# A change to a kernel

A Trainium2 kernel in raw Bass. Each change is traced through the code before it is run; then its result is given, and at the end why.

## The inputs

The reference program's inputs, by name, type and shape:

~~~text
x: float32 [1250, 512]
src: int32 [41250]
dst: int32 [41250]
edge_weight: float32 [41250]
L0_gnn_W1: float32 [512, 512]
L0_gnn_b1: float32 [512]
L0_gnn_W2: float32 [512, 512]
L0_gnn_b2: float32 [512]
L0_ffn_ln_scale: float32 [512]
L0_ffn_ln_bias: float32 [512]
L0_ffn_shared_in_w: float32 [2048, 512]
L0_ffn_shared_out_w: float32 [512, 1024]
L0_ffn_shared_out_b: float32 [512]
L0_ffn_expert_in_w: float32 [2048, 512]
L0_ffn_expert_out_weight: float32 [8, 512, 1024]
L0_ffn_expert_out_bias: float32 [8, 512]
L0_ffn_group_gate_w: float32 [2, 512]
L0_ffn_expert_gate_w: float32 [8, 512]
L0_ffn_group_bias: float32 [2]
L0_ffn_expert_bias: float32 [8]
~~~

## The kernel

This version passes the check below. Parts that the changes do not touch are left out, as marked.

~~~python
import concourse.bass as bass
from concourse import mybir
from contextlib import ExitStack
NODES, DIM, EDGES = 1250, 512, 41250
PT = 125
NT = NODES // PT
CT = DIM // 128
CH = 128
NCH = 324
CG = NCH // 3
DW = 16
NWIN = -(-NODES // DW)
DPAD = NWIN * DW
SLO = NODES // 2
HW2 = 313
SLP = 2 * HW2
KEYS = 2 * DW
NQ = 4
AHEAD = 2
NB = 4
HID = 1024
NE = 8
WS = 64.0
HS = 16.0
LNEPS = 1e-5
def gnn_ffn_kernel(nc, io, out, debug=None):
    f32, i32, i16 = mybir.dt.float32, mybir.dt.int32, mybir.dt.int16
    bf16, f16 = mybir.dt.bfloat16, mybir.dt.float16
    ALU = mybir.AluOpType
    ACT = mybir.ActivationFunctionType
    AX = mybir.AxisListType
    ds = bass.ds
    ctx = ExitStack()
    with ctx:
        size_of = {f32: 4, i32: 4, i16: 2, bf16: 2, f16: 2}
        base = 16512
        class Region:
            def __init__(self, start, size):
                self.at, self.end, self.start = start, start + size, start
            def __call__(self, name, shape, dt):
                n = size_of[dt]
                for s in shape[1:]:
                    n *= s
                t = nc.alloc_sbuf_tensor_at(name, shape, dt, offset=self.at)
                self.at += -(-n // 32) * 32
                assert self.at <= self.end, (name, self.at - self.start, self.end - self.start)
                return t
        def region(size):
            nonlocal base
            r = Region(base, size)
            base += size
            return r
        keep = region(20480 + 8704+256)
        slots = region(NE * 16384)
        share = region(40960)
        stage = region(212832 - base + 16512)
        def pb(name, banks=1, dt=f32):
            n = 512 * banks if dt == f32 else 1024 * banks
            return ctx.enter_context(nc.psum_tensor(name, [128, n], dt))
        def sem(name):
            return ctx.enter_context(nc.semaphore(name))
        x_sb = keep("x_sb", [PT, NT, DIM], f32)
        identf = keep("identf", [128, 128], f32)
        ident = keep("ident", [128, 128], f16)
        onesf = keep("onesf", [CG, NWIN], f32)
        AT_h = nc.alloc_sbuf_tensor_at("AT_h", [PT, NT, 2, DPAD], f16, offset=slots.start)
        AT_l = nc.alloc_sbuf_tensor_at("AT_l", [PT, NT, 2, DPAD], f16, offset=slots.start + NT * 2 * DPAD * 2)
        slots.at += NT * 2 * DPAD * 2 * 2
        e_src = share("e_src", [CH, NCH], i32)
        e_dst = share("e_dst", [CH, NCH], i32)
        e_w = share("e_w", [CH, NCH], f32)
        dst_c = share("dst_c", [CG, 3, CH], i32)
        slo_f = share("slo_f", [CH, NCH], f32)
        key_f = share("key_f", [CH, NCH], f32)
        wq = share("wq", [CH, NCH, NQ], bf16)
        scr0 = share("scr0", [CH, NCH], f32)
        scr1 = share("scr1", [CH, NCH], f32)
        oh_src = share("oh_src", [CH, NB * SLP], bf16)
        oh_key = share("oh_key", [CH, NB * 128], bf16)
        iota_s = share("iota_s", [CH, SLP], i16)
        iota_k = share("iota_k", [CH, NWIN * KEYS], i16)
        R = [share(f"R{i}", [128, SLP], f32) for i in range(2)]
        T = [slots(f"T{i}", [PT, 5 * 2 * KEYS], f32) for i in range(2)]
        comb = slots("comb", [128, 2 * KEYS], f32)
        tri = slots("tri", [128, 128], f32)
        dmm = slots("dmm", [CG, 6], f32)
        diag = slots("diag", [CG, 6, CG], f32)
        c_up = share("c_up", [NWIN, NCH], f32)
        c_dn = share("c_dn", [NWIN, NCH], f32)
        hit = slots("hit", [NWIN, NCH], f32)
        hit2 = slots("hit2", [NWIN, NCH], f32)
        wlim = slots("wlim", [NWIN, 2], f32)
        rcol = slots("rcol", [NWIN, 4], f32)
        pmark = keep("pmark", [1, 1], f32)
        amark = keep("amark", [1, 2], f32)
        scr_mark = keep("scr_mark", [1, 4], f32)
        rng = keep("rng", [1, NWIN * 4], i32)
        g_share = Region(share.start, 40960)
        xs = g_share("xs", [PT, NT, 2, DIM], f16)
        aggT = g_share("aggT", [128, CT, 2, NODES], f16)
        W = [slots(f"W{i}", [128, CT, 2, DIM], f16) for i in range(2)]
        xt = [slots(f"xt{i}", [PT, DIM], f32) for i in range(2)]
        raw = [stage(f"raw{i}", [128, 1024], f32) for i in range(2)]
        f_share = Region(share.start, 40960)
        zf = f_share("zf", [PT, NT, DIM], f32)
# ... lines 106 to 108 left out
        f_slots = Region(slots.start, NE * 16384)
# ... lines 110 to 136 left out
        e4 = [keep(f"e4_{i}", [PT, NT, 4], f32) for i in range(4)]
        r1 = [keep(f"r1_{i}", [PT, NT], f32) for i in range(5)]
        i4 = keep("i4", [PT, 4], f32)
        psR = [pb(f"psR{i}", 2) for i in range(2)]
        psT = [pb(f"psT{i}") for i in range(2)]
        psX = [pb(f"psX{i}") for i in range(2)]
        s_edge = [sem(f"s_edge{i}") for i in range(4)]
        s_const = sem("s_const")
        s_pc = sem("s_pc")
        s_vc = sem("s_vc")
# ... lines 147 to 151 left out
        oh_ready = sem("oh_ready")
        oh_free = sem("oh_free")
        r_full = sem("r_full")
        r_copied = sem("r_copied")
        t_full = sem("t_full")
        t_copied = sem("t_copied")
        at_hi = sem("at_hi")
        at_ready = sem("at_ready")
        s_dbg = sem("s_dbg")
        s_x = sem("s_x")
        s_bias = sem("s_bias")
        s_small = sem("s_small")
# ... lines 164 to 200 left out
        SPANS = [(0, 500), (500, 500), (1000, 250)]
        P_W, P_IN, P_OUT, P_EXP = 0, 4, 20, 24
        block = ctx.enter_context(nc.Block())
        @block.sync
        def _(sp):
            sp.dma_start(e_dst[:, :], io["e_dst"]).then_inc(s_edge[0], 16)
            sp.dma_start(dst_c[:, :, :], io["dst_c"]).then_inc(s_edge[1], 16)
            sp.dma_start(e_src[:, :], io["e_src"]).then_inc(s_edge[2], 16)
            sp.dma_start(e_w[:, :], io["e_w"]).then_inc(s_edge[3], 16)
            sp.dma_start(x_sb[:, :, :], io["x"]).then_inc(s_x, 16)
            for dst_t, name in ((b_bc[0], "b1"), (b_bc[1], "b2"), (gb10, "gb10")):
                sp.dma_start(dst_t[:, :], io[name].partition_broadcast(PT)).then_inc(s_small, 16)
            sp.dma_start(lnw[:, :, :], io["lnw"]).then_inc(s_small, 16)
            sp.dma_start(gate_raw[:, :, :], io["gate"]).then_inc(s_small, 16)
            def piece(i, p, src):
                if not isinstance(p, int) or p >= 2:
                    sp.wait_ge(w_lo, p - 1)
                sp.dma_start(raw[i][:, :], src).then_inc(s_w[i], 16)
            for p in range(P_EXP):
                name, q = ("gw", p) if p < P_IN else ("inw", p - P_IN) if p < P_OUT else ("outw", p - P_OUT)
                piece(p % 2, p, io[name][q])
            sp.wait_ge(w_lo, P_OUT + 1)
            sp.dma_start(bias9[:, :], io["bias9"]).then_inc(s_bias, 16)
            with sp.Fori(0, NE) as e:
                for q in range(4):
                    piece(q % 2, e * 4 + (P_EXP + q), io["expw"][ds(e, 1), q].rearrange("o p n -> (o p) n"))
            sp.wait_ge(s_final, NT)
            sp.dma_start(out.rearrange("(t p) n -> p t n", p=PT), x_sb[:, :, :]).then_inc(s_out, 16)
            sp.wait_ge(s_out, 16)
            if debug is not None:
                sp.wait_ge(at_ready, AHEAD + NWIN)
                sp.dma_start(debug["AT"][0], AT_h[:, :, :, :]).then_inc(s_dbg, 16)
                sp.dma_start(debug["AT"][1], AT_l[:, :, :, :]).then_inc(s_dbg, 16)
                sp.wait_ge(s_dbg, 32)
                sp.wait_ge(s_rng, 1)
                sp.dma_start(debug["rng"].rearrange("a (w k) -> a w k", k=4)[:, :, 0:3], rng[:, :].rearrange("a (w k) -> a w k", k=4)[:, :, 0:3]).then_inc(s_dbg, 16)
                sp.wait_ge(s_dbg, 48)
        @block.gpsimd
        def _(pool):
            g = nc.gpsimd
            g.memset(identf[:, :], 0.0).then_inc(s_pc, 1)
            g.memset(comb[:, :], 0.0).then_inc(s_pc, 1)
            g.memset(tri[:, :], 1.0).then_inc(s_pc, 1)
            g.memset(onesf[:, :], 1.0).then_inc(s_const, 1)
            pool.wait_ge(s_pc, 1)
            g.affine_select(out=identf[:, :], in_=identf[:, :], compare_op=ALU.not_equal, fill=1.0, base=0,
                            pattern=[[-1, 128]], channel_multiplier=1).then_inc(s_const, 1)
            pool.wait_ge(s_pc, 3)
            g.affine_select(out=tri[:, :], in_=tri[:, :], compare_op=ALU.is_gt, fill=0.0, base=0,
                            pattern=[[1, 128]], channel_multiplier=-1).then_inc(s_const, 1)
            g.iota(c_up[:, :], [[1, NCH]], base=1, channel_multiplier=0,
                   allow_small_or_imprecise_dtypes=True).then_inc(s_const, 1)
            g.iota(c_dn[:, :], [[-1, NCH]], base=NCH, channel_multiplier=0,
                   allow_small_or_imprecise_dtypes=True).then_inc(s_const, 1)
            g.iota(wlim[:, :], [[DW - 1, 2]], base=0, channel_multiplier=DW,
                   allow_small_or_imprecise_dtypes=True).then_inc(s_const, 1)
            g.iota(iota_s[:, :], [[1, SLP]], base=0, channel_multiplier=0,
                   allow_small_or_imprecise_dtypes=True).then_inc(s_const, 1)
            g.iota(iota_k[:, :], [[1, NWIN * KEYS]], base=0, channel_multiplier=0,
                   allow_small_or_imprecise_dtypes=True).then_inc(s_const, 1)
            g.iota(i4[:, :], [[-1, 4]], base=4, channel_multiplier=0,
                   allow_small_or_imprecise_dtypes=True).then_inc(s_const, 1)
            pool.wait_ge(s_pc, 2)
            cv = comb[:, :].rearrange("p (s m d) -> p m s d", s=2, m=2)
            n = 3
            for q in range(NQ):
                for s in range(2):
                    v = cv[:, 1 if q == NQ - 1 else 0, s, :]
                    last = g.affine_select(out=v, in_=v, compare_op=ALU.not_equal, fill=1.0,
                                           base=-(q * KEYS + s * DW), pattern=[[-1, DW]], channel_multiplier=1)
                    n += 1
                    last.then_inc(s_pc, 1)
                    pool.wait_ge(s_pc, n)
            g.tensor_copy(ident[:, :], identf[:, :]).then_inc(s_const, 1)
            def split(i, w):
                pool.wait_ge(t_copied, AHEAD + w + 1)
                src = T[i][:, :].rearrange("p (j m d) -> p j m d", m=2, d=DW)
                hi = AT_h[:, :, :, ds(w * DW, DW)]
                lo = AT_l[:, :, :, ds(w * DW, DW)]
                g.tensor_copy(hi, src).then_inc(at_hi, 1)
                pool.wait_ge(at_hi, w + 1)
                g.tensor_tensor(lo, src, hi, ALU.subtract).then_inc(at_ready, 1)
            g.memset(pmark[:, :], 0.0).then_inc(at_ready, AHEAD)
            split(0, 0)
            with pool.Fori(0, (NWIN - 1) // 2) as i:
                split(1, 2 * i + 1)
                split(0, 2 * i + 2)
        @block.vector
        def _(dve):
            v = nc.vector
            steps = [0]
            def link(ins):
                ins.then_inc(s_vc, 1)
                steps[0] += 1
                dve.wait_ge(s_vc, steps[0])
            def split_lo(i, p, dst):
                dve.wait_ge(w_hi, p + 1)
                v.scalar_tensor_tensor(dst[1], raw[i][:, :].rearrange("p (a n) -> p a n", a=dst[1].shape[1]), WS,
                                       dst[0], ALU.mult, ALU.subtract).then_inc(w_lo, 1)
            def rsqrt(vin, n, calls=[0]):
                vin.then_inc(s_sqin, 1)
                calls[0] += 1
                dve.wait_ge(s_sqin, calls[0])
                dve.wait_ge(s_sqout, calls[0])
                link(v.reciprocal(rx[:, 0:n], rw[:, 0:n]))
                link(v.tensor_tensor(rw[:, 0:n], rx[:, 0:n], rx[:, 0:n], ALU.mult))
                link(v.tensor_tensor(rw[:, 0:n], rw[:, 0:n], rv[:, 0:n], ALU.mult))
                link(v.tensor_scalar(rw[:, 0:n], rw[:, 0:n], -0.5, 1.5, ALU.mult, ALU.add))
                link(v.tensor_tensor(rx[:, 0:n], rx[:, 0:n], rw[:, 0:n], ALU.mult))
            def row_stats(src):
                for t in range(NT):
                    last = v.bn_stats(st6[:, t, :], src[:, t, :])
                link(last)
                for t in range(NT):
                    last = v.bn_aggr(mv[:, t, :], st6[:, t, :])
                link(last)
                rsqrt(v.tensor_scalar(rv[:, 0:NT], mv[:, :, 1], LNEPS, None, ALU.add), NT)
            dve.wait_ge(s_edge[1], 16)
            v.tensor_reduce(dmm[:, 0:3], dst_c[:, :, :], AX.X, ALU.min).then_inc(s_vc, 1)
            link(v.tensor_reduce(dmm[:, 3:6], dst_c[:, :, :], AX.X, ALU.max))
            steps[0] += 1
            dve.wait_ge(s_vc, steps[0])
            dve.wait_ge(s_const, 2)
            for k in range(6):
                v.tensor_scalar(diag[:, k, :], identf[0:CG, 0:CG], dmm[:, k:k + 1], None, ALU.mult).then_inc(s_dmm, 1)
            dve.wait_ge(s_edge[2], 16)
            dve.wait_ge(s_edge[0], 16)
            dlow, srcf, shi = scr0, scr1, slo_f
            v.tensor_single_scalar(dlow[:, :].bitcast(i32), e_dst[:, :], DW - 1, op=ALU.bitwise_and).then_inc(s_vc, 1)
            steps[0] += 1
            link(v.tensor_copy(srcf[:, :], e_src[:, :]))
# ... lines 332 to 335 left out
            dve.wait_ge(s_bc, 2)
            dve.wait_ge(s_const, 6)
            link(v.tensor_scalar(hit[:, :], psX[1][0:NWIN, 0:NCH], wlim[:, 0:1], None, ALU.is_ge))
            link(v.scalar_tensor_tensor(hit[:, :], psX[0][0:NWIN, 0:NCH], wlim[:, 1:2], hit[:, :], ALU.is_le, ALU.mult))
            v.tensor_tensor(hit2[:, :], hit[:, :], c_dn[:, :], ALU.mult).then_inc(s_vc, 1)
            steps[0] += 1
            link(v.tensor_tensor(hit[:, :], hit[:, :], c_up[:, :], ALU.mult))
            v.tensor_reduce(rcol[:, 0:1], hit2[:, :], AX.X, ALU.max).then_inc(s_vc, 1)
            steps[0] += 1
            link(v.tensor_reduce(rcol[:, 1:2], hit[:, :], AX.X, ALU.max))
            link(v.tensor_scalar(rcol[:, 2:3], rcol[:, 0:1], -1.0, float(NCH), ALU.mult, ALU.add))
            link(v.tensor_scalar(rcol[:, 2:3], rcol[:, 2:3], float(NCH - 3), None, ALU.min))
            link(v.tensor_tensor(rcol[:, 3:4], rcol[:, 1:2], rcol[:, 2:3], ALU.subtract))
            v.tensor_scalar(rcol[:, 3:4], rcol[:, 3:4], 3.0, None, ALU.max).then_inc(s_rcol, 1)
            dve.wait_ge(s_edge[3], 16)
            link(v.memset(wq[:, :, NQ - 1], 1.0))
            link(v.tensor_copy(wq[:, :, 0], e_w[:, :]))
            link(v.tensor_tensor(scr0[:, :], e_w[:, :], wq[:, :, 0], ALU.subtract))
            link(v.tensor_copy(wq[:, :, 1], scr0[:, :]))
            link(v.tensor_tensor(scr0[:, :], scr0[:, :], wq[:, :, 1], ALU.subtract))
            link(v.tensor_copy(wq[:, :, 2], scr0[:, :]))
            dve.wait_ge(s_rrow, 1)
            v.tensor_copy(rng[0:1, :].rearrange("p (w k) -> p k w", k=4)[:, 0:3, :],
                          psX[0][0:1, 0:3 * NWIN].rearrange("p (k w) -> p k w", k=3)).then_inc(s_rng, 1)
            dve.wait_ge(s_rng, 1)
            for p in range(P_IN):
# ... lines 362 to 366 left out
                                        ALU.subtract))
            link(v.memset(ones16[:, :], 1.0))
            dve.wait_ge(s_const, 10)
            v.memset(scr1[:, 0:1], 0.0).then_inc(oh_free, NB)
            with dve.Fori(0, NWIN) as w:
                c0 = dve.value_load(rng[0:1, ds(4 * w, 1)], min_val=0, max_val=NCH - 3)
                cnt = dve.value_load(rng[0:1, ds(4 * w + 1, 1)], min_val=3, max_val=NCH)
                n0 = dve.value_load(rng[0:1, ds(4 * w + 2, 1)], min_val=0, max_val=NCH * NWIN)
                with dve.Fori(0, cnt) as k:
                    c = dve.snap(c0 + k).with_bounds(min_val=0, max_val=NCH - 1)
                    slot = dve.snap((n0 + k) % NB, min_val=0, max_val=NB - 1)
                    dve.wait_ge(oh_free, n0 + k + 1)
                    v.tensor_scalar(oh_src[:, ds(slot * SLP, SLP)], iota_s[:, :], slo_f[:, ds(c, 1)], None,
                                    ALU.is_equal)
                    v.scalar_tensor_tensor(
                        oh_key[:, ds(slot * 128, 128)].rearrange("p (q k) -> p q k", q=NQ),
                        iota_k[:, ds(w * KEYS, KEYS)].unsqueeze(1).to_broadcast([CH, NQ, KEYS]),
                        key_f[:, ds(c, 1)],
                        wq[:, ds(c, 1), :].rearrange("p o q -> p (o q)").unsqueeze(2).to_broadcast([CH, NQ, KEYS]),
                        ALU.is_equal, ALU.mult).then_inc(oh_ready, 1)
            dve.wait_ge(s_x, 16)
            row_stats(x_sb)
            link(v.tensor_copy(rs[:, :], rx[:, 0:NT]))
# ... lines 390 to 398 left out
            def rows_lo(i, t, n):
                dve.wait_ge(xs_hi, n + 1)
                v.tensor_tensor(xs[:, ds(t, 1), 1, :].rearrange("p o n -> p (o n)"), xt[i][:, :],
                                xs[:, ds(t, 1), 0, :].rearrange("p o n -> p (o n)"), ALU.subtract).then_inc(xs_lo, 1)
            for t in range(NT):
                if t >= 2:
# ... lines 405 to 434 left out
            def in_piece(p):
                k, q = divmod(p - P_IN, 8)
                c, half = divmod(q, 2)
                wh = inW[1 - k][:, c:c + 1, :, half * 1024:half * 1024 + 1024]
                return wh[:, :, 0, :], wh[:, :, 1, :]
# ... lines 440 to 457 left out
            def flat_lo(t):
                dve.wait_ge(fl_hi, t + 1)
                v.tensor_tensor(flatT[:, :, 1, t * PT:(t + 1) * PT], vt[t % 2][:, :].rearrange("p (c n) -> p c n", c=CT),
                                flatT[:, :, 0, t * PT:(t + 1) * PT], ALU.subtract).then_inc(fl_lo, 1)
# ... lines 462 to 478 left out
            def wide(a):
                return a[:, :].unsqueeze(2).to_broadcast([PT, NT, 4])
# ... lines 481 to 495 left out
            def top(best, onehot):
                link(v.tensor_reduce(best[:, :], pr[:, :, :], AX.X, ALU.max))
                link(v.tensor_tensor(cand[:, :, :], pr[:, :, :], wide(best), ALU.is_equal))
                link(v.tensor_tensor(cand[:, :, :], cand[:, :, :], i4b, ALU.mult))
                link(v.tensor_reduce(den[:, :], cand[:, :, :], AX.X, ALU.max))
                link(v.tensor_tensor(onehot, cand[:, :, :], wide(den), ALU.is_equal))
# ... lines 502 to 539 left out
            def out_piece(slot, q):
                wh = outW[slot][:, 2 * q:2 * q + 2, :, :]
                return wh[:, :, 0, :], wh[:, :, 1, :]
# ... lines 543 to 554 left out
            def expert_tile(i, e, t, n):
                dve.wait_ge(out_full, 2 * NT + n + 1)
                dve.wait_ge(out_read, 2 * NT + n)
                xv = x_sb[:, ds(t, 1), :].rearrange("p o n -> p (o n)")
                return v.scalar_tensor_tensor(xv, psX[i][0:PT, :], comb8[:, ds(t, 1), ds(e, 1)].rearrange("p o n -> p (o n)"),
                                              xv, ALU.mult, ALU.add)
# ... lines 561 to 575 left out
        def _(pe):
            t = nc.tensor
            pe.wait_ge(s_dmm, 6)
            pe.wait_ge(s_const, 2)
            for k in range(6):
                last = t.matmul(psX[k // 3][0:NWIN, (k % 3) * CG:(k % 3 + 1) * CG], onesf[0:CG, 0:NWIN],
                                diag[:, k, :], start=True, stop=True)
                if k % 3 == 2:
                    last.then_inc(s_bc, 1)
            pe.wait_ge(s_rcol, 1)
            pe.wait_ge(s_const, 3)
            t.matmul(psX[0][0:1, 0:NWIN], rcol[:, 2:3], identf[0:NWIN, 0:NWIN], start=True, stop=True)
            t.matmul(psX[0][0:1, NWIN:2 * NWIN], rcol[:, 3:4], identf[0:NWIN, 0:NWIN], start=True, stop=True)
            t.matmul(psX[0][0:1, 2 * NWIN:3 * NWIN], rcol[:, 3:4], tri[0:NWIN, 0:NWIN], start=True,
                     stop=True).then_inc(s_rrow, 1)
            pe.wait_ge(s_rng, 1)
            pe.wait_ge(s_const, 10)
            def window(i, w):
                pe.wait_ge(r_copied, w + 1)
                cnt = pe.value_load(rng[0:1, ds(4 * w + 1, 1)], min_val=3, max_val=NCH)
                n0 = pe.value_load(rng[0:1, ds(4 * w + 2, 1)], min_val=0, max_val=NCH * NWIN)
                def step(k, start, stop):
                    slot = pe.snap((n0 + k) % NB, min_val=0, max_val=NB - 1)
                    pe.wait_ge(oh_ready, n0 + k + 1)
                    for h in range(2):
                        last = t.matmul(psR[i][:, h * 512:h * 512 + HW2], oh_key[:, ds(slot * 128, 128)],
                                        oh_src[:, ds(slot * SLP + h * HW2, HW2)], start=start, stop=stop)
                    last.then_inc(oh_free, 1)
                    return last
                step(0, True, False)
                with pe.Fori(1, cnt - 1) as k:
                    step(k, False, False)
                step(cnt - 1, False, True)
                t.matmul(psX[1][:, 0:1], ident[:, :], ident[:, 0:1], start=True, stop=True).then_inc(r_full, 1)
            def combine(i, w):
                pe.wait_ge(r_copied, AHEAD + w + 1)
                pe.wait_ge(t_copied, w + 1)
                for j in range(5):
                    last = t.matmul(psT[i][0:PT, j * 64:j * 64 + 64], R[i][:, j * PT:(j + 1) * PT], comb[:, :],
                                    start=True, stop=True)
                last.then_inc(t_full, 1)
            t.matmul(psX[1][:, 0:1], ident[:, :], ident[:, 0:1], start=True, stop=True).then_inc(t_full, AHEAD)
            window(0, 0)
            with pe.Fori(0, (NWIN - 1) // 2) as i:
                window(1, 2 * i + 1)
                combine(0, 2 * i)
                window(0, 2 * i + 2)
                combine(1, 2 * i + 1)
            combine(0, NWIN - 1)
            pe.wait_ge(at_ready, AHEAD + NWIN)
            with pe.Fori(0, NT) as j:
                for m in range(2):
                    for k in range(2 * NT):
                        A = (AT_h, AT_l)[k % 2]
                        last = t.matmul(psX[0][0:PT, ds(j + m * NT, 1)], A[:, k // 2, m, ds(j * PT, PT)],
                                        ones16[:, :], start=(k == 0), stop=(k == 2 * NT - 1))
            t.matmul(psX[1][:, 0:1], ident[:, :], ident[:, 0:1], start=True, stop=True).then_inc(s_deg, 1)
            def aggregate(layer):
                pe.wait_ge(xs_lo, (layer + 1) * NT)
# ... lines 635 to 745 left out
        def _(act):
            a = nc.scalar
            def split_hi(i, p, dst):
                act.wait_ge(s_w[i], (p // 2 + 1) * 16)
                a.activation(dst, raw[i][:, :].rearrange("p (a n) -> p a n", a=dst.shape[1]), ACT.Copy,
                             scale=WS).then_inc(w_hi, 1)
            for p in range(P_IN):
                split_hi(p % 2, p, W[p // 2][:, 2 * (p % 2):2 * (p % 2) + 2, 0, :])
            def evac_r(i, w):
                act.wait_ge(r_full, w + 1)
                act.wait_ge(t_full, w + 1)
                a.activation(R[i][:, :].rearrange("p (h s) -> p h s", h=2),
                             psR[i][:, :].rearrange("p (h s) -> p h s", h=2)[:, :, 0:HW2],
                             ACT.Copy).then_inc(r_copied, 1)
            def evac_t(i, w):
                act.wait_ge(t_full, AHEAD + w + 1)
                act.wait_ge(at_ready, w + 1)
                a.activation(T[i][:, :], psT[i][0:PT, 0:320], ACT.Copy).then_inc(t_copied, 1)
            act.wait_ge(s_const, 10)
            a.activation(amark[:, 0:1], ident[0:1, 0:1], ACT.Copy).then_inc(t_copied, AHEAD)
            a.activation(amark[:, 1:2], ident[0:1, 0:1], ACT.Copy).then_inc(r_copied, AHEAD)
            evac_r(0, 0)
            with act.Fori(0, (NWIN - 1) // 2) as i:
                evac_r(1, 2 * i + 1)
                evac_t(0, 2 * i)
                evac_r(0, 2 * i + 2)
                evac_t(1, 2 * i + 1)
            evac_t(0, NWIN - 1)
            def sqrt(n, calls):
                act.wait_ge(s_sqin, calls)
                a.activation(rw[:, 0:n], rv[:, 0:n], ACT.Sqrt).then_inc(s_sqout, 1)
            def rows_hi(layer):
                for t in range(NT):
                    act.wait_ge(xt_ready, layer * NT + t + 1)
                    a.activation(xs[:, t, 0, :], xt[t % 2][:, :], ACT.Copy).then_inc(xs_hi, 1)
            def agg_high(layer):
                for c in range(CT):
                    ps = agg_ps[c % 2]
                    act.wait_ge(agg_full, layer * CT + c + 1)
                    a.activation(aggT[:, c, 0, 0:1000].rearrange("p (a n) -> p a n", a=2),
                                 ps[0][:, :].rearrange("p (a n) -> p a n", a=2)[:, :, 0:500], ACT.Copy)
                    a.activation(aggT[:, c, 0, 1000:NODES], ps[1][:, 0:250], ACT.Copy).then_inc(agg_hi, 1)
            sqrt(NT, 1)
            sqrt(2 * NT, 2)
# ... lines 790 to 825 left out
            with act.Fori(0, NE // 2 - 1) as ep:
                for u in range(2):
                    act.wait_ge(out_full, ep * (2 * NT) + (2 * NT + (u + 1) * NT))
                    for q in range(4):
                        act.wait_ge(s_w[q % 2], ep * 64 + ((P_EXP + 8 + 4 * u + q) // 2 + 1) * 16)
                        a.activation(outW[1 + u][:, 2 * q:2 * q + 2, 0, :], raw[q % 2][:, :].rearrange("p (a n) -> p a n", a=2),
                                     ACT.Copy, scale=WS).then_inc(w_hi, 1)
_OUT_ROWS = NODES
DEBUG = False
def kernel(**inputs):
# ... lines 836 to 840 left out
    arrays, io = {}, {}
    def give(name, a):
        a = np.ascontiguousarray(a)
        arrays[f"in_{name}"] = a
        io[name] = nc.dram_tensor(f"in_{name}", a.shape, _mybir.dt.from_np(a.dtype), kind="ExternalInput").ap()
    def padded(a, fill):
        return np.concatenate([a, np.full(NCH * CH - EDGES, fill, a.dtype)])
    src, dst = padded(inputs["src"], 4000), padded(inputs["dst"], 2 * NODES)
    give("e_src", src.reshape(NCH, CH).T)
    give("e_dst", dst.reshape(NCH, CH).T)
    give("e_w", padded(inputs["edge_weight"], 0).reshape(NCH, CH).T)
    give("dst_c", dst.reshape(3, CG, CH).transpose(1, 0, 2))
    give("x", inputs["x"].reshape(NT, PT, DIM).transpose(1, 0, 2))
    give("b1", inputs["L0_gnn_b1"])
    give("b2", inputs["L0_gnn_b2"])
# ... lines 856 to 867 left out
    out = nc.dram_tensor("out_0_dram", (_OUT_ROWS, DIM), _mybir.dt.float32, kind="ExternalOutput").ap()
    dbg = None
    if DEBUG:
        at = nc.dram_tensor("dbg_AT", (2, PT, NT, 2, DPAD), _mybir.dt.float16, kind="ExternalOutput").ap()
        rg = nc.dram_tensor("dbg_rng", (1, NWIN * 4), _mybir.dt.int32, kind="ExternalOutput").ap()
# ... lines 873 to 877 left out
~~~

## The check

Each version is built for the chip and then run in the instruction-level simulator with its race detector on. The run must end, and the outputs must be finite and agree with the reference within bounds. A version can fail by a data race, a semaphore race, a deadlock, NaN or inf, wrong values, a read of memory that it has not written, or a refusal by the build. The simulator fills memory that was never written with NaN and refuses most reads of bytes that still belong to an earlier tile.

## Change 1, to the kernel above

~~~diff
--- before.py
+++ after.py
@@ -8,15 +8,20 @@
 CH = 128
 NCH = 324
 CG = NCH // 3
+GC = 3
+NG = NCH // GC
+NCP = NCH + GC
 DW = 16
 NWIN = -(-NODES // DW)
-DPAD = NWIN * DW
+DPAD = 1272
 SLO = NODES // 2
 HW2 = 313
 SLP = 2 * HW2
 KEYS = 2 * DW
 NQ = 4
 AHEAD = 2
+NOH = 9
+NKR = 3
 NB = 4
 HID = 1024
 NE = 8
@@ -50,7 +55,7 @@
             r = Region(base, size)
             base += size
             return r
-        keep = region(20480 + 8704+256)
+        keep = region(20480 + 8704 + 896)
         slots = region(NE * 16384)
         share = region(40960)
         stage = region(212832 - base + 16512)
@@ -66,40 +71,56 @@
         AT_h = nc.alloc_sbuf_tensor_at("AT_h", [PT, NT, 2, DPAD], f16, offset=slots.start)
         AT_l = nc.alloc_sbuf_tensor_at("AT_l", [PT, NT, 2, DPAD], f16, offset=slots.start + NT * 2 * DPAD * 2)
         slots.at += NT * 2 * DPAD * 2 * 2
-        e_src = share("e_src", [CH, NCH], i32)
-        e_dst = share("e_dst", [CH, NCH], i32)
-        e_w = share("e_w", [CH, NCH], f32)
-        dst_c = share("dst_c", [CG, 3, CH], i32)
-        slo_f = share("slo_f", [CH, NCH], f32)
-        key_f = share("key_f", [CH, NCH], f32)
-        wq = share("wq", [CH, NCH, NQ], bf16)
-        scr0 = share("scr0", [CH, NCH], f32)
-        scr1 = share("scr1", [CH, NCH], f32)
-        oh_src = share("oh_src", [CH, NB * SLP], bf16)
-        oh_key = share("oh_key", [CH, NB * 128], bf16)
+        prep = Region(share.at, 13000)
+        e_src = prep("e_src", [CH, NCP], i32)
+        e_dst = prep("e_dst", [CH, NCP], i32)
+        e_w = prep("e_w", [CH, NCP], f32)
+        scr0 = prep("scr0", [CH, NCP], f32)
+        scr1 = prep("scr1", [CH, NCP], f32)
+        c_up = prep("c_up", [NWIN, NCH], f32)
+        c_dn = prep("c_dn", [NWIN, NCH], f32)
+        oh_src = share("oh_src", [CH, NOH * SLP], bf16)
+        share.at = max(share.at, prep.at)
+        oh_key = share("oh_key", [CH, NKR * 4 * 128], bf16)
+        eq = share("eq", [CH, NKR, 4, KEYS], bf16)
+        key_g = share("key_g", [CH, NG, 4], f32)
+        slo_f = share("slo_f", [CH, NCP], f32)
+        key_f = share("key_f", [CH, NCP], f32)
+        wq = share("wq", [CH, NCP, NQ], bf16)
         iota_s = share("iota_s", [CH, SLP], i16)
         iota_k = share("iota_k", [CH, NWIN * KEYS], i16)
         R = [share(f"R{i}", [128, SLP], f32) for i in range(2)]
+        prep3 = Region(slots.at, 2560)
+        step_d = prep3("step_d", [CG, 3, CH], f32)
+        ends_f = prep3("ends_f", [1, 2, NG], f32)
         T = [slots(f"T{i}", [PT, 5 * 2 * KEYS], f32) for i in range(2)]
         comb = slots("comb", [128, 2 * KEYS], f32)
         tri = slots("tri", [128, 128], f32)
         dmm = slots("dmm", [CG, 6], f32)
+        dst_c = slots("dst_c", [CG, 3, CH + 1], i32)
+        viol = slots("viol", [CG, 2], f32)
+        vrow = slots("vrow", [1, 4], f32)
+        ones1 = slots("ones1", [1, 128], f32)
         diag = slots("diag", [CG, 6, CG], f32)
-        c_up = share("c_up", [NWIN, NCH], f32)
-        c_dn = share("c_dn", [NWIN, NCH], f32)
-        hit = slots("hit", [NWIN, NCH], f32)
-        hit2 = slots("hit2", [NWIN, NCH], f32)
+        prep2 = Region(slots.at, 4096)
+        hit = prep2("hit", [NWIN, NCH], f32)
+        hit2 = prep2("hit2", [NWIN, NCH], f32)
+        ends_i = prep2("ends_i", [1, 2, NG], i32)
+        base_f = prep2("base_f", [1, NG + 1], f32)
+        xt = [slots(f"xt{i}", [PT, DIM], f32) for i in range(2)]
         wlim = slots("wlim", [NWIN, 2], f32)
         rcol = slots("rcol", [NWIN, 4], f32)
+        marks = keep("marks", [1, 8], f32)
         pmark = keep("pmark", [1, 1], f32)
         amark = keep("amark", [1, 2], f32)
+        base_i = keep("base_i", [1, NG + 4], i32)
+        flag_i = keep("flag_i", [1, 1], i32)
         scr_mark = keep("scr_mark", [1, 4], f32)
         rng = keep("rng", [1, NWIN * 4], i32)
         g_share = Region(share.start, 40960)
         xs = g_share("xs", [PT, NT, 2, DIM], f16)
         aggT = g_share("aggT", [128, CT, 2, NODES], f16)
         W = [slots(f"W{i}", [128, CT, 2, DIM], f16) for i in range(2)]
-        xt = [slots(f"xt{i}", [PT, DIM], f32) for i in range(2)]
         raw = [stage(f"raw{i}", [128, 1024], f32) for i in range(2)]
         f_share = Region(share.start, 40960)
         zf = f_share("zf", [PT, NT, DIM], f32)
@@ -137,10 +158,11 @@
         e4 = [keep(f"e4_{i}", [PT, NT, 4], f32) for i in range(4)]
         r1 = [keep(f"r1_{i}", [PT, NT], f32) for i in range(5)]
         i4 = keep("i4", [PT, 4], f32)
+        print("SPACE", keep.end - keep.at, slots.end - slots.at, f_slots.end - f_slots.at, share.end-share.at, stage.end - stage.at)
         psR = [pb(f"psR{i}", 2) for i in range(2)]
         psT = [pb(f"psT{i}") for i in range(2)]
         psX = [pb(f"psX{i}") for i in range(2)]
-        s_edge = [sem(f"s_edge{i}") for i in range(4)]
+        s_edge = [sem(f"s_edge{i}") for i in range(5)]
         s_const = sem("s_const")
         s_pc = sem("s_pc")
         s_vc = sem("s_vc")
@@ -157,6 +179,21 @@
         t_copied = sem("t_copied")
         at_hi = sem("at_hi")
         at_ready = sem("at_ready")
+        s_viol = sem("s_viol")
+        s_flagps = sem("s_flagps")
+        g_start = sem("g_start")
+        s_base = sem("s_base")
+        s_bb = sem("s_bb")
+        s_flag = sem("s_flag")
+        g_oh = sem("g_oh")
+        g_eq = sem("g_eq")
+        g_q = sem("g_q")
+        g_sum = sem("g_sum")
+        g_rc = sem("g_rc")
+        g_comb = sem("g_comb")
+        g_hi = sem("g_hi")
+        g_lo = sem("g_lo")
+        g_zero = sem("g_zero")
         s_dbg = sem("s_dbg")
         s_x = sem("s_x")
         s_bias = sem("s_bias")
@@ -205,6 +242,7 @@
         def _(sp):
             sp.dma_start(e_dst[:, :], io["e_dst"]).then_inc(s_edge[0], 16)
             sp.dma_start(dst_c[:, :, :], io["dst_c"]).then_inc(s_edge[1], 16)
+            sp.dma_start(ends_i[:, :, :], io["ends"]).then_inc(s_edge[4], 16)
             sp.dma_start(e_src[:, :], io["e_src"]).then_inc(s_edge[2], 16)
             sp.dma_start(e_w[:, :], io["e_w"]).then_inc(s_edge[3], 16)
             sp.dma_start(x_sb[:, :, :], io["x"]).then_inc(s_x, 16)
@@ -272,19 +310,35 @@
                     last.then_inc(s_pc, 1)
                     pool.wait_ge(s_pc, n)
             g.tensor_copy(ident[:, :], identf[:, :]).then_inc(s_const, 1)
-            def split(i, w):
-                pool.wait_ge(t_copied, AHEAD + w + 1)
-                src = T[i][:, :].rearrange("p (j m d) -> p j m d", m=2, d=DW)
-                hi = AT_h[:, :, :, ds(w * DW, DW)]
-                lo = AT_l[:, :, :, ds(w * DW, DW)]
-                g.tensor_copy(hi, src).then_inc(at_hi, 1)
-                pool.wait_ge(at_hi, w + 1)
-                g.tensor_tensor(lo, src, hi, ALU.subtract).then_inc(at_ready, 1)
-            g.memset(pmark[:, :], 0.0).then_inc(at_ready, AHEAD)
-            split(0, 0)
-            with pool.Fori(0, (NWIN - 1) // 2) as i:
-                split(1, 2 * i + 1)
-                split(0, 2 * i + 2)
+            pool.wait_ge(s_flag, 1)
+            fast = pool.value_load(flag_i[0:1, 0:1])
+            with pool.If(fast > 0):
+                g.memset(AT_l[:, :, 1, :], 0.0).then_inc(g_zero, 1)
+                def keys(u, n):
+                    slot = u % NKR
+                    pool.wait_ge(g_eq, n + 1)
+                    pool.wait_ge(g_sum, n + 1)
+                    g.tensor_tensor(oh_key[:, slot * 512:(slot + 1) * 512].rearrange("p (c q k) -> p c q k", c=4, q=NQ),
+                                    eq[:, slot].unsqueeze(2).to_broadcast([CH, 4, NQ, KEYS]),
+                                    wq[:, ds(n * GC, 4), :].unsqueeze(3).to_broadcast([CH, 4, NQ, KEYS]),
+                                    ALU.mult).then_inc(g_q, 1)
+                with pool.Fori(0, NG // 6) as i:
+                    for u in range(6):
+                        keys(u, i * 6 + u)
+            with pool.Else():
+                def split(i, w):
+                    pool.wait_ge(t_copied, AHEAD + w + 1)
+                    src = T[i][:, :].rearrange("p (j m d) -> p j m d", m=2, d=DW)
+                    hi = AT_h[:, :, :, ds(w * DW, DW)]
+                    lo = AT_l[:, :, :, ds(w * DW, DW)]
+                    g.tensor_copy(hi, src).then_inc(at_hi, 1)
+                    pool.wait_ge(at_hi, w + 1)
+                    g.tensor_tensor(lo, src, hi, ALU.subtract).then_inc(at_ready, 1)
+                g.memset(pmark[:, :], 0.0).then_inc(at_ready, AHEAD)
+                split(0, 0)
+                with pool.Fori(0, (NWIN - 1) // 2) as i:
+                    split(1, 2 * i + 1)
+                    split(0, 2 * i + 2)
         @block.vector
         def _(dve):
             v = nc.vector
@@ -316,13 +370,28 @@
                 link(last)
                 rsqrt(v.tensor_scalar(rv[:, 0:NT], mv[:, :, 1], LNEPS, None, ALU.add), NT)
             dve.wait_ge(s_edge[1], 16)
-            v.tensor_reduce(dmm[:, 0:3], dst_c[:, :, :], AX.X, ALU.min).then_inc(s_vc, 1)
-            link(v.tensor_reduce(dmm[:, 3:6], dst_c[:, :, :], AX.X, ALU.max))
+            v.tensor_reduce(dmm[:, 0:3], dst_c[:, :, 0:CH], AX.X, ALU.min).then_inc(s_vc, 1)
+            link(v.tensor_reduce(dmm[:, 3:6], dst_c[:, :, 0:CH], AX.X, ALU.max))
             steps[0] += 1
             dve.wait_ge(s_vc, steps[0])
             dve.wait_ge(s_const, 2)
             for k in range(6):
                 v.tensor_scalar(diag[:, k, :], identf[0:CG, 0:CG], dmm[:, k:k + 1], None, ALU.mult).then_inc(s_dmm, 1)
+            link(v.tensor_tensor(step_d[:, :, :], dst_c[:, :, 1:CH + 1], dst_c[:, :, 0:CH], ALU.subtract))
+            link(v.tensor_reduce(viol[:, 0:1], step_d[:, :, :], AX.XY, ALU.min))
+            v.tensor_scalar(viol[:, 1:2], viol[:, 0:1], 0.0, None, ALU.is_lt).then_inc(s_viol, 1)
+            dve.wait_ge(s_edge[4], 16)
+            link(v.tensor_copy(ends_f[:, :, :], ends_i[:, :, :]))
+            link(v.memset(base_f[:, 0:1], 0.0))
+            link(v.memset(base_f[:, NG:NG + 1], float(NODES)))
+            link(v.tensor_scalar(base_f[:, 1:NG], ends_f[:, 0, 0:NG - 1], 1.0, None, ALU.add))
+            link(v.memset(ones1[:, :], 1.0))
+            v.tensor_copy(base_i[0:1, 0:NG], base_f[:, 0:NG]).then_inc(s_base, 1)
+            link(v.tensor_tensor(ends_f[:, 1, 0:NG - 1], ends_f[:, 0, 0:NG - 1], ends_f[:, 1, 0:NG - 1], ALU.is_ge))
+            link(v.tensor_tensor(ends_f[:, 0, :], base_f[:, 1:NG + 1], base_f[:, 0:NG], ALU.subtract))
+            link(v.tensor_reduce(vrow[:, 0:1], ends_f[:, 0, :], AX.X, ALU.max))
+            link(v.tensor_reduce(vrow[:, 1:2], ends_f[:, 1, 0:NG - 1], AX.X, ALU.max))
+            link(v.scalar_tensor_tensor(vrow[:, 2:3], vrow[:, 0:1], float(DW), vrow[:, 1:2], ALU.is_gt, ALU.add))
             dve.wait_ge(s_edge[2], 16)
             dve.wait_ge(s_edge[0], 16)
             dlow, srcf, shi = scr0, scr1, slo_f
@@ -354,6 +423,28 @@
             link(v.tensor_copy(wq[:, :, 1], scr0[:, :]))
             link(v.tensor_tensor(scr0[:, :], scr0[:, :], wq[:, :, 1], ALU.subtract))
             link(v.tensor_copy(wq[:, :, 2], scr0[:, :]))
+            dve.wait_ge(s_bb, 1)
+            bb = psX[1][:, 0:NG]
+            for part in range(2):
+                if part == 0:
+                    def cut(a):
+                        return a[:, 0:NCH].rearrange("p (g k) -> p g k", k=GC)
+                    kk, n = key_g[:, :, 0:GC], GC
+                else:
+                    def cut(a):
+                        return a[:, GC:NCP].rearrange("p (g k) -> p g k", k=GC)[:, :, 0:1]
+                    kk, n = key_g[:, :, GC:GC + 1], 1
+                rel = scr0[:, 0:NG * n].rearrange("p (g k) -> p g k", k=n)
+                fit = scr1[:, 0:NG * n].rearrange("p (g k) -> p g k", k=n)
+                link(v.tensor_tensor(rel, cut(e_dst), bb.unsqueeze(2).to_broadcast([CH, NG, n]), ALU.subtract))
+                link(v.tensor_scalar(fit, rel, 0.0, None, ALU.is_ge))
+                link(v.scalar_tensor_tensor(fit, rel, float(DW), fit, ALU.is_lt, ALU.mult))
+                link(v.tensor_scalar(kk, cut(e_src), float(SLO), float(DW), ALU.is_ge, ALU.mult))
+                link(v.tensor_tensor(kk, kk, rel, ALU.add))
+                link(v.scalar_tensor_tensor(kk, kk, 1.0, fit, ALU.add, ALU.mult))
+            dve.wait_ge(s_flagps, 1)
+            link(v.tensor_tensor(vrow[:, 3:4], psX[0][0:1, 500:501], vrow[:, 2:3], ALU.add))
+            link(v.tensor_scalar(flag_i[:, :], vrow[:, 3:4], 0.5, None, ALU.is_lt))
             dve.wait_ge(s_rrow, 1)
             v.tensor_copy(rng[0:1, :].rearrange("p (w k) -> p k w", k=4)[:, 0:3, :],
                           psX[0][0:1, 0:3 * NWIN].rearrange("p (k w) -> p k w", k=3)).then_inc(s_rng, 1)
@@ -368,22 +459,64 @@
             link(v.memset(ones16[:, :], 1.0))
             dve.wait_ge(s_const, 10)
             v.memset(scr1[:, 0:1], 0.0).then_inc(oh_free, NB)
-            with dve.Fori(0, NWIN) as w:
-                c0 = dve.value_load(rng[0:1, ds(4 * w, 1)], min_val=0, max_val=NCH - 3)
-                cnt = dve.value_load(rng[0:1, ds(4 * w + 1, 1)], min_val=3, max_val=NCH)
-                n0 = dve.value_load(rng[0:1, ds(4 * w + 2, 1)], min_val=0, max_val=NCH * NWIN)
-                with dve.Fori(0, cnt) as k:
-                    c = dve.snap(c0 + k).with_bounds(min_val=0, max_val=NCH - 1)
-                    slot = dve.snap((n0 + k) % NB, min_val=0, max_val=NB - 1)
-                    dve.wait_ge(oh_free, n0 + k + 1)
-                    v.tensor_scalar(oh_src[:, ds(slot * SLP, SLP)], iota_s[:, :], slo_f[:, ds(c, 1)], None,
-                                    ALU.is_equal)
-                    v.scalar_tensor_tensor(
-                        oh_key[:, ds(slot * 128, 128)].rearrange("p (q k) -> p q k", q=NQ),
-                        iota_k[:, ds(w * KEYS, KEYS)].unsqueeze(1).to_broadcast([CH, NQ, KEYS]),
-                        key_f[:, ds(c, 1)],
-                        wq[:, ds(c, 1), :].rearrange("p o q -> p (o q)").unsqueeze(2).to_broadcast([CH, NQ, KEYS]),
-                        ALU.is_equal, ALU.mult).then_inc(oh_ready, 1)
+            v.memset(marks[:, 0:1], 0.0).then_inc(g_lo, AHEAD)
+            v.memset(marks[:, 1:2], 0.0).then_inc(g_q, NKR)
+            v.memset(marks[:, 2:3], 0.0).then_inc(g_sum, NKR)
+            v.memset(marks[:, 3:4], 0.0).then_inc(g_rc, AHEAD)
+            v.memset(marks[:, 4:5], 0.0).then_inc(g_hi, 1)
+            v.memset(marks[:, 5:6], 0.0).then_inc(g_start, 1)
+            v.memset(scr1[:, 1:2], 0.0).then_inc(s_flag, 1)
+            fast = dve.value_load(flag_i[0:1, 0:1])
+            def source(slot, c):
+                v.tensor_scalar(oh_src[:, slot * SLP:(slot + 1) * SLP], iota_s[:, :], slo_f[:, ds(c, 1)], None,
+                                ALU.is_equal).then_inc(g_oh, 1)
+            def group(u, n):
+                dve.wait_ge(g_sum, n + 2)
+                for k in range(1, GC + 1):
+                    source((u * GC + k) % NOH, n * GC + k)
+                dve.wait_ge(g_q, n + 1)
+                v.tensor_tensor(eq[:, u % NKR], iota_k[:, 1:KEYS + 1].unsqueeze(1).to_broadcast([CH, 4, KEYS]),
+                                key_g[:, ds(n, 1), :].rearrange("p o c -> p (o c)").unsqueeze(2).to_broadcast(
+                                    [CH, 4, KEYS]), ALU.is_equal).then_inc(g_eq, 1)
+            def low(i, n, b):
+                dve.wait_ge(g_hi, n + 2)
+                dve.wait_ge(g_lo, n + AHEAD)
+                v.tensor_tensor(AT_l[:, :, 0, ds(b, DW)],
+                                psT[i][0:PT, 0:320].rearrange("p (j m d) -> p m j d", m=2, d=DW)[:, 0],
+                                AT_h[:, :, 0, ds(b, DW)], ALU.subtract).then_inc(g_lo, 1)
+            def base(eng, n):
+                return eng.value_load(base_i[0:1, ds(n, 1)]).with_bounds(min_val=0, max_val=NODES)
+            with dve.If(fast > 0):
+                dve.wait_ge(g_start, 1)
+                source(0, 0)
+                for n in range(3):
+                    group(n, n)
+                with dve.Fori(0, (NG - 6) // 6) as i:
+                    for u in range(6):
+                        group(u + 3, i * 6 + (u + 3))
+                        low(u % 2, i * 6 + u, base(dve, i * 6 + u))
+                for n in range(NG - 3, NG):
+                    group(n, n)
+                    low((n - 3) % 2, n - 3, base(dve, n - 3))
+                for n in range(NG - 3, NG):
+                    low(n % 2, n, base(dve, n))
+            with dve.Else():
+                with dve.Fori(0, NWIN) as w:
+                    c0 = dve.value_load(rng[0:1, ds(4 * w, 1)], min_val=0, max_val=NCH - 3)
+                    cnt = dve.value_load(rng[0:1, ds(4 * w + 1, 1)], min_val=3, max_val=NCH)
+                    n0 = dve.value_load(rng[0:1, ds(4 * w + 2, 1)], min_val=0, max_val=NCH * NWIN)
+                    with dve.Fori(0, cnt) as k:
+                        c = dve.snap(c0 + k).with_bounds(min_val=0, max_val=NCH - 1)
+                        slot = dve.snap((n0 + k) % NB, min_val=0, max_val=NB - 1)
+                        dve.wait_ge(oh_free, n0 + k + 1)
+                        v.tensor_scalar(oh_src[:, ds(slot * SLP, SLP)], iota_s[:, :], slo_f[:, ds(c, 1)], None,
+                                        ALU.is_equal)
+                        v.scalar_tensor_tensor(
+                            oh_key[:, ds(slot * 128, 128)].rearrange("p (q k) -> p q k", q=NQ),
+                            iota_k[:, ds(w * KEYS, KEYS)].unsqueeze(1).to_broadcast([CH, NQ, KEYS]),
+                            key_f[:, ds(c, 1)],
+                            wq[:, ds(c, 1), :].rearrange("p o q -> p (o q)").unsqueeze(2).to_broadcast([CH, NQ, KEYS]),
+                            ALU.is_equal, ALU.mult).then_inc(oh_ready, 1)
             dve.wait_ge(s_x, 16)
             row_stats(x_sb)
             link(v.tensor_copy(rs[:, :], rx[:, 0:NT]))
@@ -582,7 +715,11 @@
                                 diag[:, k, :], start=True, stop=True)
                 if k % 3 == 2:
                     last.then_inc(s_bc, 1)
+            pe.wait_ge(s_viol, 1)
+            t.matmul(psX[0][0:1, 500:501], viol[:, 1:2], onesf[0:CG, 0:1], start=True, stop=True).then_inc(s_flagps, 1)
             pe.wait_ge(s_rcol, 1)
+            pe.wait_ge(s_base, 1)
+            t.matmul(psX[1][:, 0:NG], ones1[:, :], base_f[:, 0:NG], start=True, stop=True).then_inc(s_bb, 1)
             pe.wait_ge(s_const, 3)
             t.matmul(psX[0][0:1, 0:NWIN], rcol[:, 2:3], identf[0:NWIN, 0:NWIN], start=True, stop=True)
             t.matmul(psX[0][0:1, NWIN:2 * NWIN], rcol[:, 3:4], identf[0:NWIN, 0:NWIN], start=True, stop=True)
@@ -614,15 +751,49 @@
                     last = t.matmul(psT[i][0:PT, j * 64:j * 64 + 64], R[i][:, j * PT:(j + 1) * PT], comb[:, :],
                                     start=True, stop=True)
                 last.then_inc(t_full, 1)
-            t.matmul(psX[1][:, 0:1], ident[:, :], ident[:, 0:1], start=True, stop=True).then_inc(t_full, AHEAD)
-            window(0, 0)
-            with pe.Fori(0, (NWIN - 1) // 2) as i:
-                window(1, 2 * i + 1)
-                combine(0, 2 * i)
-                window(0, 2 * i + 2)
-                combine(1, 2 * i + 1)
-            combine(0, NWIN - 1)
-            pe.wait_ge(at_ready, AHEAD + NWIN)
+            pe.wait_ge(s_flag, 1)
+            fast = pe.value_load(flag_i[0:1, 0:1])
+            def sums(u, n):
+                pe.wait_ge(g_oh, n * GC + (GC + 1))
+                pe.wait_ge(g_q, n + (NKR + 1))
+                pe.wait_ge(g_rc, n + 1)
+                for k in range(GC + 1):
+                    c = (u * GC + k) % NOH
+                    for h in range(2):
+                        last = t.matmul(psR[u % 2][:, h * 512:h * 512 + HW2],
+                                        oh_key[:, (u % NKR) * 512 + k * 128:(u % NKR) * 512 + (k + 1) * 128],
+                                        oh_src[:, c * SLP + h * HW2:c * SLP + (h + 1) * HW2], start=(k == 0),
+                                        stop=(k == GC))
+                last.then_inc(g_sum, 1)
+            def parts(i, n):
+                pe.wait_ge(g_rc, n + (AHEAD + 1))
+                pe.wait_ge(g_lo, n + 1)
+                for j in range(5):
+                    last = t.matmul(psT[i][0:PT, j * 64:j * 64 + 64], R[i][:, j * PT:(j + 1) * PT], comb[:, :],
+                                    start=True, stop=True)
+                last.then_inc(g_comb, 1)
+            with pe.If(fast > 0):
+                sums(0, 0)
+                with pe.Fori(0, (NG - 6) // 6) as i:
+                    for u in range(6):
+                        sums(u + 1, i * 6 + (u + 1))
+                        parts(u % 2, i * 6 + u)
+                for n in range(NG - 6, NG - 1):
+                    sums(n + 1, n + 1)
+                    parts(n % 2, n)
+                parts(1, NG - 1)
+                pe.wait_ge(g_lo, AHEAD + NG)
+                pe.wait_ge(g_zero, 1)
+            with pe.Else():
+                t.matmul(psX[1][:, 0:1], ident[:, :], ident[:, 0:1], start=True, stop=True).then_inc(t_full, AHEAD)
+                window(0, 0)
+                with pe.Fori(0, (NWIN - 1) // 2) as i:
+                    window(1, 2 * i + 1)
+                    combine(0, 2 * i)
+                    window(0, 2 * i + 2)
+                    combine(1, 2 * i + 1)
+                combine(0, NWIN - 1)
+                pe.wait_ge(at_ready, AHEAD + NWIN)
             with pe.Fori(0, NT) as j:
                 for m in range(2):
                     for k in range(2 * NT):
@@ -761,16 +932,41 @@
                 act.wait_ge(t_full, AHEAD + w + 1)
                 act.wait_ge(at_ready, w + 1)
                 a.activation(T[i][:, :], psT[i][0:PT, 0:320], ACT.Copy).then_inc(t_copied, 1)
-            act.wait_ge(s_const, 10)
-            a.activation(amark[:, 0:1], ident[0:1, 0:1], ACT.Copy).then_inc(t_copied, AHEAD)
-            a.activation(amark[:, 1:2], ident[0:1, 0:1], ACT.Copy).then_inc(r_copied, AHEAD)
-            evac_r(0, 0)
-            with act.Fori(0, (NWIN - 1) // 2) as i:
-                evac_r(1, 2 * i + 1)
-                evac_t(0, 2 * i)
-                evac_r(0, 2 * i + 2)
-                evac_t(1, 2 * i + 1)
-            evac_t(0, NWIN - 1)
+            act.wait_ge(s_flag, 1)
+            fast = act.value_load(flag_i[0:1, 0:1])
+            def copy_sums(i, n):
+                act.wait_ge(g_sum, n + (NKR + 1))
+                a.activation(R[i][:, :].rearrange("p (h s) -> p h s", h=2),
+                             psR[i][:, :].rearrange("p (h s) -> p h s", h=2)[:, :, 0:HW2],
+                             ACT.Copy).then_inc(g_rc, 1)
+            def high(i, n, b):
+                act.wait_ge(g_comb, n + 1)
+                act.wait_ge(g_hi, n + 1)
+                a.activation(AT_h[:, :, :, ds(b, DW)], psT[i][0:PT, 0:320].rearrange("p (j m d) -> p j m d", m=2, d=DW),
+                             ACT.Copy).then_inc(g_hi, 1)
+            def act_base(n):
+                return act.value_load(base_i[0:1, ds(n, 1)]).with_bounds(min_val=0, max_val=NODES)
+            with act.If(fast > 0):
+                copy_sums(0, 0)
+                with act.Fori(0, (NG - 6) // 6) as i:
+                    for u in range(6):
+                        copy_sums((u + 1) % 2, i * 6 + (u + 1))
+                        high(u % 2, i * 6 + u, act_base(i * 6 + u))
+                for n in range(NG - 6, NG - 1):
+                    copy_sums((n + 1) % 2, n + 1)
+                    high(n % 2, n, act_base(n))
+                high(1, NG - 1, act_base(NG - 1))
+            with act.Else():
+                act.wait_ge(s_const, 10)
+                a.activation(amark[:, 0:1], ident[0:1, 0:1], ACT.Copy).then_inc(t_copied, AHEAD)
+                a.activation(amark[:, 1:2], ident[0:1, 0:1], ACT.Copy).then_inc(r_copied, AHEAD)
+                evac_r(0, 0)
+                with act.Fori(0, (NWIN - 1) // 2) as i:
+                    evac_r(1, 2 * i + 1)
+                    evac_t(0, 2 * i)
+                    evac_r(0, 2 * i + 2)
+                    evac_t(1, 2 * i + 1)
+                evac_t(0, NWIN - 1)
             def sqrt(n, calls):
                 act.wait_ge(s_sqin, calls)
                 a.activation(rw[:, 0:n], rv[:, 0:n], ACT.Sqrt).then_inc(s_sqout, 1)
@@ -844,12 +1040,15 @@
         arrays[f"in_{name}"] = a
         io[name] = nc.dram_tensor(f"in_{name}", a.shape, _mybir.dt.from_np(a.dtype), kind="ExternalInput").ap()
     def padded(a, fill):
-        return np.concatenate([a, np.full(NCH * CH - EDGES, fill, a.dtype)])
+        return np.concatenate([a, np.full(NCP * CH - EDGES, fill, a.dtype)])
     src, dst = padded(inputs["src"], 4000), padded(inputs["dst"], 2 * NODES)
-    give("e_src", src.reshape(NCH, CH).T)
-    give("e_dst", dst.reshape(NCH, CH).T)
-    give("e_w", padded(inputs["edge_weight"], 0).reshape(NCH, CH).T)
-    give("dst_c", dst.reshape(3, CG, CH).transpose(1, 0, 2))
+    give("e_src", src.reshape(NCP, CH).T)
+    give("e_dst", dst.reshape(NCP, CH).T)
+    give("e_w", padded(inputs["edge_weight"], 0).reshape(NCP, CH).T)
+    by_chunk = np.concatenate([dst.reshape(NCP, CH)[:NCH], dst.reshape(NCP, CH)[1:NCH + 1, :1]], axis=1)
+    give("dst_c", by_chunk.reshape(3, CG, CH + 1).transpose(1, 0, 2))
+    by_group = dst.reshape(NCP // GC, GC, CH)
+    give("ends", np.stack([by_group[:NG, GC - 1, CH - 1], by_group[1:NG + 1, 0, CH - 1]])[None])
     give("x", inputs["x"].reshape(NT, PT, DIM).transpose(1, 0, 2))
     give("b1", inputs["L0_gnn_b1"])
     give("b2", inputs["L0_gnn_b2"])
~~~

### Trace

1. The diff, in order.
- Constants: GC=3, NG=108, NCP=327, DPAD=1272, NOH=9, NKR=3.
- Memory: `keep` grows by 640 bytes. `prep` lies under `oh_src`, `prep3` under `T`, `prep2` under `xt`. New buffers include `eq`, `key_g`, `base_i`, `flag_i` and `marks`.
- Semaphores: a fifth `s_edge`, `s_viol`, `s_flagps`, `s_base`, `s_bb`, `s_flag`, and the `g_*` family.
- Sync queue: a DMA into `ends_i`.
- Pool: an `If` with `keys` and the zeroing of `AT_l` plane 1; the old `split` goes under `Else`.
- Vector: violation test, bases, `key_g`, flag, then `group` and `low`, or the old loop.
- Tensor: two small matmuls into `psX`, then `sums` and `parts`, or the old loop.
- Scalar: `copy_sums` and `high`, or the old loop.
- Host: padding to NCP chunks, wider `dst_c`, new `ends`.

2. Space in `slots` (131072 bytes). AT takes 2·10·2·1272·2 = 101760. T adds 2560, comb 256, tri 512, dmm 32, dst_c 1568, viol 32, vrow 32, ones1 512, diag 2592, xt 4096, wlim 32, rcol 32 and W 16384. The sum is 130400, which leaves 672. `prep2` holds 1312+1312+864+448 = 3936 of 4096. `prep3` holds 1536+864 = 2400 of 2560. `prep` needs 9184 of 13000. `share` ends near 33504 of 40960. `keep` gains 512 bytes of buffers for 640 bytes of room. `stage` loses 640 bytes; its remaining contents are not printed, so its total cannot be formed.

3. Aliases. Does `oh_src` destroy live preparation data? Its fast-path writes are issued on the Vector queue after the Vector reads of `e_src`, `e_dst`, `scr0` and `c_up`, and the linked chain ends before `s_flag`. `T` is written only under `Else`, after `s_flag`, when `step_d` and `ends_f` are finished. `base_f` is read by the Tensor matmul that raises `s_bb`, and Vector waits for that before it reaches `xt`. These overlaps are safe.

4. Host shapes and ranges. 327·128 = 41856 padded edges make 109 groups, so `by_group[1:109]` exists. `wq[:, ds(n*GC,4)]` ends at 325 ≤ 327 for n=107. Chunk 324 is the largest given to `source`. A base is at most 1250, and 1250+16 = 1266 ≤ 1272. The indices are in range.

5. Ring counts on the fast path. `group(n)` waits `g_sum >= n+2`. The marks gave 3, so this means sums up to n-2 are done. Source slot (3n+3)%9 held chunk 3n-6, last used by sums n-2, which is covered. `eq` reuse waits `g_q >= n+1`, meaning keys n-3 are done. `oh_key` reuse waits `g_sum >= n+1`, meaning sums n-3 are done. Six bodies advance 18 chunks, and 18%9 = 0, so static slots stay consistent.

6. Trip counts and progress. Vector performs groups 0–2, then 17·6 gives groups 3–104 with lows 0–101, then groups 105–107 with lows 102–104, then lows 105–107. Tensor performs sums 0–102 and parts 0–101 before its tail; Scalar matches with copies and highs; Pool performs 18·6 = 108 keys. At the start, `group(2)` needs `g_sum` = 4, which sums 0 supplies after four sources and keys 0. In the middle, group n+3 needs sums n+1, which precede parts n on Tensor and need only lows far behind. No cycle appears.

7. PSUM reuse. `parts(n+2)` waits `g_lo >= n+3`. Low n makes `g_lo` 2+n+1 = n+3, so `psT` has been read. `low(n)` waits `g_hi >= n+2`, so Scalar has left that bank before Vector reads it. `copy_sums(n+1)` overwrites `R` only after sums n+1, which follow parts n-1 on Tensor. The Trainium skill's TensorE page states that matmuls start and end in program order, so that is ordered.

8. Is `AT_h` protected while `low` reads it? `high(n)` writes 16 columns at `b_n`; `low(n)` reads `AT_h[:, :, 0, ds(b, DW)]` at the same base. `base_f[1:NG]` is the last destination of the previous group plus one, so bases need not be 16 apart. With 384 edges per group and about 33 per node, the stride is about 11 or 12. Take b_n = 100 and b_{n+1} = 112: `low(n)` reads columns 100–115, and `high(n+1)` writes 112–127. Columns 112–115 are shared.

9. What could order `high(n+1)` after `low(n)`? `high(n+1)` waits `g_comb >= n+2`, so parts n+1 is done. Parts n+1 waited `g_lo >= n+2`, which proves 2+n increments, so only lows up to n-1. Its other wait, `g_hi >= n+2`, is satisfied by `high(n)`, Scalar's own work and the same count that releases `low(n)`. Preceding Scalar work is `copy_sums(n+2)`, which depends on group n+2, and Vector issues that before `low(n-1)`. With n=0: after `high(0)`, `g_hi` is 2; `low(0)` is released, while `high(1)` needs `g_comb` 2, and of `g_lo` parts 1 needs only 2, already given by the mark. Nothing orders the Scalar write against the Vector read. The affected low columns are later overwritten by `low(n+1)`, so final values may survive, but the access pair is a race. It requires `fast > 0`, meaning sorted destinations and strides of at most 16; the input data is not printed.

10. Preparation accesses to `psX[0]`, taken on either path. Tensor runs `t.matmul(psX[0][0:1, 500:501], viol...)` after `s_viol`. Of Tensor's work Vector waits only for `s_bc >= 2` before reading `psX[0][0:NWIN, 0:NCH]` for `hit`. `psX[0]` is one 512-float bank, and partition 0 is common to both. `s_flagps` is waited much later. The Trainium skill's PSUM page says that a Tensor write and a Vector access to one bank and quadrant collide even at different columns.

11. The second such pair. Vector reads `psX[0][0:1, 500:501]` after `s_flagps`, while the three row matmuls may be writing columns 0–236 of that bank; `s_rrow` is waited only afterwards. The Vector work between makes actual overlap unlikely in both cases, but no semaphore orders them. The bytes are disjoint, so this depends on bank-level detection.

12. Remaining checks. The flag is written and linked before `s_flag`. `AT_l` plane 1 is zeroed and waited through `g_zero`; plane 0 is completed through `g_lo` 2+108. Mark increments precede `s_flag`, hence the Pool and Scalar increments. `bb` is the only PSUM operand of its instruction. Lines of `aggregate` are partly left out; nothing is assumed there.

13. Weighing: deadlock, space and uninitialized reads find no printed support. The unordered `psX[0]` bank pairs are met first if disjoint columns count. On the fast path, overlapping `AT_h` bytes between `high(n+1)` and `low(n)` are a direct data race. The forecast is a data race; the doubt is which branch the data takes and how strictly banks are checked.

Verdict before the run: it fails with a data race (chance of passing: 21 in 100).

### Result

The version failed with a data race.

~~~text
PsumBankConflict: PSUM bank conflict (core 0): DVE READ(psX0) and the earlier PE WRITE(psX0) both use PSUM bank 6, partitions 0-31, and nothing orders them: the earlier instruction is PE instruction #7 and engine DVE is only synchronized with PE instructions through #6.
Prior Instruction I-2201 :  PE Matmult wait:S[s_viol]>=1 out=[dt.float32@psX0_set+500:[[512, 1], [1, 1]]] in=[dt.float32@onesf_52_set:[[79, 108], [1, 1]], dt.float32@viol_81_set+1:[[2, 108], [1, 1]]] start_tensor_calc=True stop_tensor_calc=True tile_size=(128, 32) tile_position=(0, 0)  update:S[s_flagps]++1
Current Instruction I-509 : DVE TensorScalarPtr wait:S[s_vc]>=21 out=[dt.float32@hit_85_set:[[324, 79], [1, 324]]] in=[dt.float32@psX0_set:[[512, 79], [1, 324]], dt.float32@wlim_91_set+1:[[2, 79], [1, 1]], dt.float32@hit_85_set:[[324, 79], [1, 324]]] op0=AluOpType.is_le reverse0=False op1=AluOpType.mult reverse1=False apply_transpose=False is_tensor_scalar_addr=False is_scalar_tensor_tensor=True is_tensor_tensor_scan=False negate_second_output=False  update:S[s_vc]++1
~~~

## Trying a fix

Step 10 found it: PE #7 is the s_viol matmul into psX0+500, the DVE read the wlim[1] hit test. Steps 11 and 9 name sibling gaps, mended too. Also, the s_flag memset of scr1[:, 1:2], at byte 5252, lies under oh_src slot 4 (5008–6259), which group(1) rewrites unwaited.

~~~diff
--- before.py
+++ after.py
@@ -466,5 +466,5 @@
             v.memset(marks[:, 4:5], 0.0).then_inc(g_hi, 1)
             v.memset(marks[:, 5:6], 0.0).then_inc(g_start, 1)
-            v.memset(scr1[:, 1:2], 0.0).then_inc(s_flag, 1)
+            v.memset(marks[:, 6:7], 0.0).then_inc(s_flag, 1)
             fast = dve.value_load(flag_i[0:1, 0:1])
             def source(slot, c):
@@ -716,6 +716,4 @@
                 if k % 3 == 2:
                     last.then_inc(s_bc, 1)
-            pe.wait_ge(s_viol, 1)
-            t.matmul(psX[0][0:1, 500:501], viol[:, 1:2], onesf[0:CG, 0:1], start=True, stop=True).then_inc(s_flagps, 1)
             pe.wait_ge(s_rcol, 1)
             pe.wait_ge(s_base, 1)
@@ -726,4 +724,6 @@
             t.matmul(psX[0][0:1, 2 * NWIN:3 * NWIN], rcol[:, 3:4], tri[0:NWIN, 0:NWIN], start=True,
                      stop=True).then_inc(s_rrow, 1)
+            pe.wait_ge(s_viol, 1)
+            t.matmul(psX[0][0:1, 500:501], viol[:, 1:2], onesf[0:CG, 0:1], start=True, stop=True).then_inc(s_flagps, 1)
             pe.wait_ge(s_rng, 1)
             pe.wait_ge(s_const, 10)
@@ -941,4 +941,5 @@
                              ACT.Copy).then_inc(g_rc, 1)
             def high(i, n, b):
+                act.wait_ge(g_lo, n + AHEAD)
                 act.wait_ge(g_comb, n + 1)
                 act.wait_ge(g_hi, n + 1)
~~~

The flag matmul now follows s_rcol, hence both hit reads, and follows the row matmuls, so s_flagps covers every early write to psX[0]. In high(n), g_lo >= n + 2 means low(n-1) has read AT_h; low(n-1) needs only high(n-1) and group(n+2), whose sums(n) precede it, so no cycle appears. No space is added. The fast path has not yet been run, so its strided AT_l accesses, register loads or values may still hide a fault. Chance of passing: 72 in 100.

The patched version passed the check.

The run confirms that the reported bank pair is ordered; it was not run on a chip. The patch cures that fault. It gives up letting `high(n)` overlap `low(n-1)`. That wait and the `marks[:, 6:7]` hunk were not tested alone, and the input's branch is not shown. The forecast's "needs only" is false: `low(n-1)` also waits `g_lo >= n + 1`, thus `low(n-2)`, which adds no cycle.

## Why change 1 failed

The Trainium skill's PSUM page decides the case: ordering is needed per bank and quadrant, not per address, so disjoint columns do not help. Before the change, the next Tensor writes to `psX[0]` after the `diag` matmuls stood behind `pe.wait_ge(s_rcol, 1)`.

A chip has the same hazard: by the same page, accesses that coincide raise `PSUM_COLLISION`, and the reader mostly gets wrong data. Whether they coincide here is timing, not run.

The trace in hindsight. The forecast was right and rested on the real cause. Step 10 decided it, and the result settles its doubt, since disjoint columns of one bank do count. Step 9 gives the condition for `fast > 0` incompletely: `vrow[:, 1:2]` also requires each group's last destination, except the last group's, to lie below the destination that ends the next chunk.

Step 11's second bank pair was not reported, because the run stopped first; the patched version orders it, as the flag matmul now follows the row matmuls and `s_flagps` follows them all. The `AT_h` overlap of steps 8 and 9 was not reported either. On the printed waits it stands, and the patched version closes it: `act.wait_ge(g_lo, n + AHEAD)` makes `high(n)` follow `low(n-1)`. Step 3 left out the memset of `scr1[:, 1:2]`, which raises `s_flag` itself and lies under `oh_src`; no run shows whether the check would refuse that pair of Vector writes. The remark that real overlap is unlikely is a guess. Step 12 left `aggregate` open.

To carry over. When a change adds a small matmul into a free column of a PSUM bank already in use, check that every other engine's access to that bank and quadrant is ordered against it by a semaphore, in both directions.
